# A change to a kernel

A Trainium2 kernel in raw Bass. Each change is traced through the code before it is run; then its result is given, and at the end why.

## The inputs

The reference program's inputs, by name, type and shape:

~~~text
x: float32 [16, 128, 128]
ctx_1024: float32 [16, 128, 128]
fside_Bx16xSxS2_0: float32 [16, 16, 128, 128]
L0_xattn_Wq: float32 [128, 128]
L0_xattn_bq: float32 [128]
L0_xattn_Wk: float32 [128, 128]
L0_xattn_bk: float32 [128]
L0_xattn_Wv: float32 [128, 128]
L0_xattn_bv: float32 [128]
L0_xattn_Wo: float32 [128, 128]
L0_xattn_bo: float32 [128]
L0_ffn_ln1_g: float32 [128]
L0_ffn_ln1_b: float32 [128]
L0_ffn_ln2_g: float32 [128]
L0_ffn_ln2_b: float32 [128]
L0_ffn_wq: float32 [128, 128]
L0_ffn_bq: float32 [128]
L0_ffn_wk: float32 [128, 128]
L0_ffn_bk: float32 [128]
L0_ffn_wv: float32 [128, 128]
L0_ffn_bv: float32 [128]
L0_ffn_wo: float32 [128, 128]
L0_ffn_bo: float32 [128]
L0_ffn_gate_w: float32 [128, 8]
L0_ffn_gate_b: float32 [8]
L0_ffn_w1: float32 [8, 128, 512]
L0_ffn_b1: float32 [8, 512]
L0_ffn_w2: float32 [8, 512, 128]
L0_ffn_b2: float32 [8, 128]
~~~

## The kernel

This version passes the check below. Parts that the changes do not touch are left out, as marked.

~~~python
import numpy as np
from contextlib import ExitStack
import concourse.bass as bass
from concourse import mybir
B, S, D = 16, 128, 128
NH, HD = 16, 8
E, F = 8, 512
FC = F // 128
EPS = 1e-5
SCALE = HD ** -0.5
G = 4
NG = NH // G
PAIR = 2 * S
NPAIR = B // 2
UNROLL = 4
NT = 3
ROWS = NT * NT * HD
KROWS = 96
VC = 32
MASKED = -1e30
TR = D // HD
TQ = S // TR
TILE = 128
NTILES = B * S // TILE + E - 1
TBUF = 4
WIDTH = 2 * D + 1
SELF, CROSS, FFN = 0, 1, 2
PERM_M = NG + 1
def wait(eng, sem, value, apart=None):
    if not isinstance(value, int) or value > 0:
        eng.wait_ge(sem, value)
        if apart is not None and not isinstance(value, int):
            eng.sem_inc(apart, 1)
class Step:
    def __init__(self, eng, layer, t):
        fixed = isinstance(t, int)
        snap = (lambda v: v) if fixed else eng.snap
        self.layer, self.t = layer, t
# ... lines 39 to 41 left out
    def batch(self, k):
        return self.first + (B * self.layer + k)
    def group(self, k, g):
        return self.groups + (B * NG * self.layer + k * NG + g)
    def maxuse(self, k, g):
        return self.maxes + (B * PERM_M * (self.layer - 1) + k * PERM_M + g)
    def pair(self, j):
        return self.t * 2 + (NPAIR * self.layer + j)
    def turn(self, j):
        return self.t + (NPAIR // 2 * self.layer + j // 2)
def ahead(eng, st, j, last, count):
    if not last or j < count:
        return st, j
    return (Step(eng, st.layer + 1, 0), j - count) if st.layer < FFN else None
def build(nc, a, out):
    f32, bf16, i32 = mybir.dt.float32, mybir.dt.bfloat16, mybir.dt.int32
    ALU, ACT, AX = mybir.AluOpType, mybir.ActivationFunctionType, mybir.AxisListType
    ctx = ExitStack()
    with ctx:
        def sb(name, shape, dt=f32):
            return ctx.enter_context(nc.sbuf_tensor(name, shape, dt))
        def sem(name):
            return ctx.enter_context(nc.semaphore(name))
        x_sb = sb("x_sb", [128, B, D])
        y_sb = sb("y_sb", [128, B, D])
        xn = sb("xn", [128, 2, 2, D])
# ... lines 68 to 79 left out
        rows_out = bias_in[:].rearrange("p a h k -> p (a h k)")[:, 0:B * WIDTH].rearrange("p (b w) -> p b w", w=WIDTH)
# ... lines 81 to 99 left out
        cols = sb("cols", [128, 8])
        xbq_scaled = sb("xbq_scaled", [128, 1])
        rows = sb("rows", [128, 4, D])
        gate_w = sb("gate_w", [128, E])
# ... lines 104 to 108 left out
        hn2T = sb("hn2T", [128, B * S])
        logits = sb("logits", [128, B, E])
# ... lines 111 to 116 left out
        before = sb("before", [128, 128])
# ... lines 118 to 134 left out
        def stack_tail(i):
            return stack[64:KROWS, i, :, :, :].rearrange("p w h k -> p (w h k)").bitcast(f32)
        pb = ctx.enter_context(nc.psum_tensor("prep_bank", [128, 512], f32))
        fb = ctx.enter_context(nc.psum_tensor("finish_bank", [128, 512], f32))
        sbk = [ctx.enter_context(nc.psum_tensor(f"score_bank{i}", [128, G * S], f32)) for i in range(2)]
        mbk = [ctx.enter_context(nc.psum_tensor(f"max_bank{i}", [128, G * S], f32)) for i in range(2)]
        obk = [ctx.enter_context(nc.psum_tensor(f"out_bank{i}", [128, NG * S], f32)) for i in range(2)]
        scratch = nc.dram_tensor("parts_scratch", (2, 2, NT, HD, NH, PAIR), bf16, kind="Internal").ap()
        row_elems = NH * PAIR
        routed = nc.dram_tensor("routed_rows", (NTILES * TILE, WIDTH), f32, kind="Internal").ap()
        WRITES, READS = 2 * 16, (NT + 1) * 16
# ... lines 146 to 164 left out
        s_xn = sem("xn_ready")
        s_t = sem("transposed")
# ... lines 167 to 175 left out
        s_v = sem("v_ready")
# ... lines 177 to 180 left out
        s_e = sem("scores_ready")
# ... lines 182 to 191 left out
        s_res = sem("residual_done")
        s_g = sem("gate_products")
        s_hn2 = sem("hn2T_ready")
        s_copied = sem("rows_copied")
        s_rr = sem("rows_summed")
# ... lines 197 to 209 left out
        s_midp = sem("hidden_transposed")
        s_midT = sem("midT_ready")
        s_dn = sem("expert_output")
        s_moe_out = sem("moe_ready")
        s_sum = sem("tile_summed")
        P_CREDIT, PV_CREDIT, OEV_CREDIT, OTR_CREDIT, RES_CREDIT, MFREE_CREDIT = 2, 4, 2, 2, 1, 2
        SUM_CREDIT, COPY_CREDIT, HN2_CREDIT, MIDT_CREDIT, DN_CREDIT = 2, 2, 1, 1, 1
        block = ctx.enter_context(nc.Block())
        def steps(eng, layer, slot):
            def body(t, last):
                st = Step(eng, layer, t)
                for k in range(UNROLL):
                    slot(st, k, last)
            with eng.Fori(0, B // UNROLL - 1) as t:
                body(t, False)
            body(B // UNROLL - 1, True)
# ... lines 226 to 232 left out
        def due(s, k, ahead):
            return 0 <= s + ahead < NTILES if isinstance(s, int) else True
        @block.sync
        def _(sp):
            xr = a["x"].rearrange("b s d -> s b d")
            sp.dma_start(x_sb[:, 0:UNROLL, :], xr[:, 0:UNROLL, :]).then_inc(s_x[0], 16)
            sp.dma_start(x_sb[:, UNROLL:B, :], xr[:, UNROLL:B, :]).then_inc(s_x[1], 16)
            for k in wx:
                sp.dma_start(wx[k][:], a["w_" + k]).then_inc(s_w, 16)
            sp.dma_start(wxo[:].rearrange("p d n -> p (d n)"),
                         bass.AP(tensor=a["w_xo"].tensor, offset=a["w_xo"].offset,
                                 ap=[[0, TQ], [HD * D, TR], [1, HD * D]])).then_inc(s_w, 16)
            sp.dma_start(cols[:], a["cols"]).then_inc(s_w, 16)
            for i, k in enumerate(("xbv", "xbo", "fbv", "fbo")):
                sp.dma_start(rows[:, i, :], a[k].partition_broadcast(128)).then_inc(s_w, 16)
            sp.dma_start(gate_w[:], a["gate_w"]).then_inc(s_w, 16)
            sp.dma_start(gate_b[:], a["gate_b"].partition_broadcast(128)).then_inc(s_w, 16)
            def write_parts(st, j):
# ... lines 251 to 293 left out
            def slot(st, k, last):
                j = k // 2
                pair_next, pair_after = ahead(sp, st, j + 1, last, 2), ahead(sp, st, j + 2, last, 2)
                if st.layer == SELF and last and k == 0:
                    for i in range(2):
                        load_ctx(Step(sp, CROSS, 0), i)
                if st.layer == CROSS and k % 2 == 0 and not last:
                    load_ctx(st, j + 2)
                if k % 2 == 0 and pair_next:
                    read_stack(*pair_next)
                if st.layer == SELF and last and k == 1:
                    load_bias(Step(sp, CROSS, 0), 2)
                if st.layer == CROSS and not (last and k >= 1):
                    load_bias(st, k + 3)
                if k % 2 == 1 and pair_after:
                    write_parts(*pair_after)
# ... lines 310 to 319 left out
            def load_values(i, buf):
                wait(sp, s_xT, i + (1 - TBUF))
                sp.dma_start(tile_xn[:, buf, :], routed[bass.ds(i * TILE, TILE), 0:D]).then_inc(s_values[buf], 16)
            def load_residuals(i, buf):
                wait(sp, s_stored[buf], (i - buf) * (16 // TBUF))
                sp.dma_start(tile_res[:, buf, :], routed[bass.ds(i * TILE, TILE), D:WIDTH]).then_inc(s_residuals[buf], 16)
# ... lines 326 to 341 left out
        def _(pool):
# ... lines 343 to 355 left out
            def constants_of_layers():
                pool.wait_ge(s_pool_const, 4)
                nc.gpsimd.affine_select(out=pick[:], in_=pick[:], compare_op=ALU.not_equal, fill=1.0, base=0,
                                        pattern=[[-1, NH], [0, S]], channel_multiplier=1).then_inc(s_pool_const, 1)
                nc.gpsimd.affine_select(out=in_block[:], in_=in_block[:], compare_op=ALU.is_ge, fill=0.0, base=0,
                                        pattern=[[-TR, TQ]], channel_multiplier=1).then_inc(s_pool_const, 1)
                nc.gpsimd.affine_select(out=before[:], in_=before[:], compare_op=ALU.is_gt, fill=0.0, base=0,
                                        pattern=[[1, 128]], channel_multiplier=-1).then_inc(s_pool_const, 1)
                pool.wait_ge(s_pool_const, 7)
                nc.gpsimd.affine_select(out=pick[:], in_=pick[:], compare_op=ALU.not_equal, fill=1.0, base=-NH,
                                        pattern=[[-1, NH], [0, S]], channel_multiplier=1).then_inc(s_pool_const, 1)
                nc.gpsimd.affine_select(out=in_block[:], in_=in_block[:], compare_op=ALU.is_ge, fill=0.0, base=TR - 1,
                                        pattern=[[TR, TQ]], channel_multiplier=-1).then_inc(s_pool_const, 1)
                nc.gpsimd.iota(expert_no[:], pattern=[[1, E]], base=0, channel_multiplier=0,
                               allow_small_or_imprecise_dtypes=True).then_inc(s_pool_const, 1)
                nc.gpsimd.iota(tile_ends[:], pattern=[[TILE, B]], base=0, channel_multiplier=0,
                               allow_small_or_imprecise_dtypes=True).then_inc(s_pool_const, 1)
                nc.gpsimd.iota(tile_no[:], pattern=[[1, NTILES]], base=0, channel_multiplier=0,
                               allow_small_or_imprecise_dtypes=True).then_inc(s_pool_const, 1)
                nc.gpsimd.iota(filler[:].bitcast(i32)[:, 2 * D:WIDTH], pattern=[[0, 1]], base=B * S,
                               channel_multiplier=1).then_inc(s_pool_const, 1)
            def inverse_deviation(norm_no):
                wait(pool, s_mv, norm_no * 2 + 2, s_apart_pool)
                nc.gpsimd.tensor_scalar(vareps[:], meanvar[:, :, 1], EPS, None, ALU.add).then_inc(s_ve, 1)
                wait(pool, s_ve, norm_no + 1)
                nc.gpsimd.tensor_tensor(rstd[:], vareps[:], minus_half[:], ALU.pow).then_inc(s_rstd, 1)
            def norm_no(st, j):
                return st.pair(j) if st.layer < FFN else (st.t * 4 + (2 * NPAIR + 2 * j))
            def start_pair(st, j):
                inverse_deviation(norm_no(st, j))
                if st.layer == FFN:
                    inverse_deviation(norm_no(st, j) + 1)
                if st.layer != SELF:
                    wait(pool, s_xn, st.pair(j) * 2 + 2)
                    res = x_sb if st.layer == CROSS else y_sb
                    row = rows[:, 1 if st.layer == CROSS else 3, :]
                    for s in range(2):
                        r = res[:, st.first + (2 * j + s), :]
                        last = nc.gpsimd.tensor_tensor(r, r, row, ALU.add)
                    last.then_inc(s_resbias, 1)
            def low_parts(st, j):
                i = j % 2
                n = 1 if st.layer == SELF else 2
                wait(pool, s_mid, st.pair(j) + 1)
                nc.gpsimd.tensor_tensor(parts[:, i, 2, 0:n, :], rest[:, 0:n, :], parts[:, i, 1, 0:n, :],
                                        ALU.subtract).then_inc(s_lo, 1)
            def self_values(st, j):
                wait(pool, s_xn, st.pair(j) * 2 + 2)
                for s in range(2):
                    wait(pool, s_pv, (st.pair(j) * 2 - 2) * NG + PV_CREDIT, s_apart_pool)
                    nc.gpsimd.tensor_copy(vaug[:, (2 * j + s) % UNROLL, :, 0:HD],
                                          xn[:, j % 2, s, :].rearrange("p (d h) -> p h d", d=HD)).then_inc(s_v, 1)
            z = Step(pool, SELF, 0)
            start_pair(z, 0)
            low_parts(z, 0)
            pool.wait_ge(s_dve_const, 1)
            start_pair(z, 1)
            self_values(z, 0)
            low_parts(z, 1)
            constants_of_layers()
            pool.wait_ge(s_w, 16 * 15)
            def slot(st, k, last):
                j = k // 2
                pair_after = ahead(pool, st, j + 2, last, 2)
                if k % 2 == 0 and pair_after:
                    start_pair(*pair_after)
                if k % 2 == 1:
                    if st.layer == SELF and not (last and j == 1):
                        self_values(st, j + 1)
                    if pair_after:
                        low_parts(*pair_after)
            for layer in (SELF, CROSS, FFN):
                steps(pool, layer, slot)
            pool.wait_ge(s_e, 2 * B * NG)
            nc.gpsimd.iota(rows_out.bitcast(i32)[:, :, 2 * D], pattern=[[S, B]], base=0,
                           channel_multiplier=1).then_inc(s_rr, 1)
            with pool.Fori(0, NPAIR) as t:
                inverse_deviation(t + 4 * NPAIR)
                nc.gpsimd.tensor_tensor(rows_out[:, bass.ds(t * 2, 2), D:2 * D], x_sb[:, bass.ds(t * 2, 2), :],
                                        y_sb[:, bass.ds(t * 2, 2), :], ALU.add).then_inc(s_rr, 1)
            pool.wait_ge(s_fill, 16)
            pool.wait_ge(s_rr, NPAIR + 1)
            pool.wait_ge(s_copied, NPAIR + COPY_CREDIT)
            pool.wait_ge(s_route, 1)
            for n in range(B):
                nc.gpsimd.indirect_dma_start(
                    out=routed, out_offset=bass.IndirectOffsetOnAxis(ap=position_i[:, n:n + 1], axis=0),
                    in_=rows_out[:, n, :], in_offset=None).then_inc(s_routed, 16)
            def store_tile(i, buf):
                wait(pool, s_sum, i + (1 + SUM_CREDIT), s_apart_pool)
                nc.gpsimd.indirect_dma_start(
                    out=out.rearrange("b s d -> (b s) d"),
# ... lines 448 to 456 left out
        def _(pe):
            def mm(o, lhsT, rhs, start=True, stop=True, **kw):
                return nc.tensor.matmul(o, lhsT, rhs, start=start, stop=stop, **kw)
            def tr(o, src, stop=True):
                return nc.tensor.matmul(o, src, ident[:], start=True, stop=stop, is_transpose=True)
            def transposes(st, j):
                i = j % 2
                wait(pe, s_xn, st.pair(j) * 2 + 2)
                if st.layer == SELF:
                    wait(pe, s_r1, st.pair(j))
                elif st.layer == CROSS:
                    wait(pe, s_ctx[i], st.t * 16 + (j // 2 * 16 + 16))
                for s in range(2):
                    last = tr(pb[:, s * S:(s + 1) * S], xn[:, i, s, :])
                if st.layer == CROSS:
                    for s in range(2):
                        last = tr(pb[:, PAIR + s * S:PAIR + (s + 1) * S], ctx_in[:, i, s, :])
                last.then_inc(s_t, 1)
            def qk_products(st, j):
                i, key_side = j % 2, 1 if st.layer == CROSS else 0
                wq, wk = ("xq", "xk") if st.layer == CROSS else ("fq", "fk")
                wait(pe, s_hT, st.pair(j) + 1 - NPAIR)
                mm(pb[:, 0:PAIR], wx[wq][:], hT[:, i, 0, :])
                mm(pb[:, PAIR:2 * PAIR], wx[wk][:], hT[:, i, key_side, :]).then_inc(s_qkp, 1)
            def v_products(st, j):
                i, key_side = j % 2, 1 if st.layer == CROSS else 0
                wv = wx["xv" if st.layer == CROSS else "fv"]
                for s in range(2):
                    last = mm(pb[:, s * S:(s + 1) * S], hT[:, i, key_side, s * S:(s + 1) * S], wv[:])
                last.then_inc(s_vp, 1)
            def score_maxes(st, k, g):
                wait(pe, s_mfree, st.maxuse(k, g) + (1 - 2 + MFREE_CREDIT))
                if g == 0:
                    wait(pe, s_stack[k // 2 % 2], st.turn(k // 2) * READS + READS)
                i, s, bank = k // 2 % 2, k % 2, mbk[(k * PERM_M + g) % 2]
                for h in range(G):
                    last = mm(bank[:, h * S:(h + 1) * S],
                              stack[:, i, 0, g * G + h, s * S:(s + 1) * S], stack[:, i, 1, g * G + h, s * S:(s + 1) * S])
                last.then_inc(s_mp, 1)
# ... lines 496 to 500 left out
            def scores(st, k, g):
                i, s, bank = k // 2 % 2, k % 2, sbk[g % 2]
                wait(pe, s_p, st.group(k, g) + (1 - 2 + P_CREDIT))
                if g == 0:
                    wait(pe, s_stack[i], st.turn(k // 2) * READS + READS)
                    if st.layer == CROSS:
                        wait(pe, s_bias[k % 4], (st.t + k // 4) * 32 + 32)
                    if st.layer != SELF:
                        wait(pe, s_mfree, st.maxuse(k, NG) + (1 + MFREE_CREDIT))
                for h in range(G):
                    o, head = bank[:, h * S:(h + 1) * S], g * G + h
                    q = stack[:, i, 0, head, s * S:(s + 1) * S]
                    key = stack[:, i, 1, head, s * S:(s + 1) * S]
                    if st.layer == SELF:
                        mm(o, identb[:], causal[:], stop=False)
                    elif st.layer == CROSS:
                        tr(o, bias_in[:, k % 4, head, :], stop=False)
                    last = mm(o, key, q, start=st.layer == FFN, stop=st.layer == SELF)
                    if st.layer != SELF:
                        last = mm(o, pick[:, head, :], maxT[:, k % 2, :], start=False)
                last.then_inc(s_e, 1)
# ... lines 522 to 530 left out
            def out_transposed(st, k):
                wait(pe, s_oevac, st.batch(k) + (1 + OEV_CREDIT))
                wait(pe, s_res, st.batch(k) + (1 - 1 + RES_CREDIT))
                for g in range(NG):
                    last = tr(fb[:, g * S:(g + 1) * S], outT[:, k % 2, g * S:(g + 1) * S])
                last.then_inc(s_otr, 1)
            def attention_transposed(st, k):
                wait(pe, s_att, st.batch(k) + 1)
                tr(fb[:, 0:S], att[:]).then_inc(s_atr, 1)
            def out_projected(st, k):
                if st.layer == CROSS:
                    wait(pe, s_att, st.batch(k) + 1)
                    for d in range(HD):
                        last = mm(fb[:, 0:D], att_sel[:, d, :, :].rearrange("p h t -> p (h t)"), wxo[:, d, :],
                                  start=d == 0, stop=d == HD - 1)
                    last.then_inc(s_oproj, 1)
                else:
                    wait(pe, s_attT, st.batch(k) + (1 - 2 * B))
                    mm(fb[:, 0:D], attT[:], wx["fo"][:]).then_inc(s_oproj, 1)
            pe.sem_inc(s_pv, PV_CREDIT)
            pe.sem_inc(s_otr, OTR_CREDIT)
            pe.sem_inc(s_dn, DN_CREDIT)
            pe.wait_ge(s_ident, 6)
            def next_transposes(st, k, last):
                j = k // 2
                if st.layer != SELF:
                    wait(pe, s_v, st.batch(2 * (j + 1)))
                elif last and j == 0:
                    wait(pe, s_r1, NPAIR)
                elif last:
                    wait(pe, s_qk, 1)
                transposes(*ahead(pe, st, j + 2, last, 2))
            z = Step(pe, SELF, 0)
            transposes(z, 0)
            transposes(z, 1)
            pe.wait_ge(s_dve_const, 2)
            scores(z, 0, 0)
            scores(z, 0, 1)
            pe.wait_ge(s_pool_const, 8)
            pe.wait_ge(s_dve_const, 4)
            pe.wait_ge(s_w, 16 * 15)
            def slot(st, k, last):
                j = k // 2
                full = st.layer != SELF
                batch_next, batch_after = ahead(pe, st, k + 1, last, UNROLL), ahead(pe, st, k + 2, last, UNROLL)
                pair_next, pair_after = ahead(pe, st, j + 1, last, 2), ahead(pe, st, j + 2, last, 2)
                maxes_next = batch_next and batch_next[0].layer != SELF
                maxes_after = batch_after and batch_after[0].layer != SELF
                add_outputs(st, k, 0)
                if maxes_next:
                    score_maxes(*batch_next, 3)
                scores(st, k, 2)
                add_outputs(st, k, 1)
                scores(st, k, 3)
                if maxes_next:
                    max_transposed(*batch_next)
                add_outputs(st, k, 2)
                if batch_next:
                    scores(*batch_next, 0)
                add_outputs(st, k, 3)
                if batch_next and st.layer != CROSS:
                    scores(*batch_next, 1)
                if maxes_after and k % 2 == 1:
                    score_maxes(*batch_after, 0)
                out_transposed(st, k)
                early = st.layer == CROSS and pair_after[0].layer == CROSS
                if k % 2 == 0 and early:
                    next_transposes(st, k, last)
                if st.layer == CROSS:
                    scores(*batch_next, 1)
                if maxes_after and k % 2 == 0:
                    score_maxes(*batch_after, 0)
                if maxes_after:
                    score_maxes(*batch_after, 1)
                if k % 2 == 0 and pair_after and not early:
                    next_transposes(st, k, last)
                if k % 2 == 0 and early:
                    qk_products(*pair_after)
                if k % 2 == 1 and pair_next and pair_next[0].layer != SELF:
                    held = pair_after or pair_next
                    wait(pe, s_qk, held[0].pair(held[1]) + (1 - NPAIR))
                    v_products(*pair_next)
                if st.layer == FFN:
                    attention_transposed(st, k)
                if maxes_after:
                    score_maxes(*batch_after, 2)
                if k % 2 == 0 and not early and pair_after and pair_after[0].layer != SELF:
                    qk_products(*pair_after)
                if full:
                    out_projected(st, k)
            for layer in (SELF, CROSS, FFN):
                steps(pe, layer, slot)
            pe.wait_ge(s_v, 3 * B)
            pe.wait_ge(s_res, 3 * B + RES_CREDIT)
            with pe.Fori(0, NPAIR // 2) as t:
                for i in range(2):
                    pe.wait_ge(s_xn, t * 4 + (3 * B + 2 + 2 * i))
                    pe.wait_ge(s_hn2, t * 2 + (i + HN2_CREDIT))
                    for s in range(2):
                        last = tr(pb[:, s * S:(s + 1) * S], xn[:, i, s, :])
                    last.then_inc(s_t, 1)
            pe.wait_ge(s_hn2, NPAIR + HN2_CREDIT)
            for n in range(B):
                last = mm(fb[:, n * E:(n + 1) * E], hn2T[:, n * S:(n + 1) * S], gate_w[:])
            last.then_inc(s_g, 1)
            pe.wait_ge(s_onehot, 1)
            mm(fb[:, 0:B * E], before[:], onehot[:].rearrange("p b e -> p (b e)"))
            mm(fb[:, B * E:2 * B * E], ones[:], onehot[:].rearrange("p b e -> p (b e)")).then_inc(s_rank, 1)
            def expert(i):
                return pe.value_load(tile_expert_i[0:1, i:i + 1] if isinstance(i, int)
                                     else tile_expert_i[0:1, bass.ds(i, 1)], min_val=0, max_val=E - 1)
            def tile_transposed(i, k):
                wait(pe, s_values[k % TBUF], (i - k % TBUF) * (16 // TBUF) + 16)
                wait(pe, s_tT, i - 1)
                tr((pb, fb)[k % 2][:, 0:S], tile_xn[:, k % TBUF, :]).then_inc(s_xT, 1)
            def hidden(i, k):
                e = expert(i)
                wait(pe, s_tT, i + 1)
                wait(pe, s_mid2, i - 1)
                mm(sbk[k % 2][:], hn2T_tile[:, k % 2, :], w1[:, bass.ds(e, 1), :].rearrange("p o f -> p (o f)")).then_inc(s_up, 1)
            def hidden_transposed(i, k):
                wait(pe, s_mid2, i + 1)
                wait(pe, s_midT, i + (1 - 2 + MIDT_CREDIT))
                for c in range(FC):
                    last = tr(mbk[k % 2][:, c * S:(c + 1) * S], mid[:, k % 2, c * 128:(c + 1) * 128])
                last.then_inc(s_midp, 1)
            def expert_output(i, k):
                e = expert(i)
                wait(pe, s_midT, i + (1 + MIDT_CREDIT))
                wait(pe, s_moe_out, i + (1 - 2 + SUM_CREDIT))
                for c in range(FC):
                    last = mm(obk[k % 2][:, 0:D], midT[:, k % 2, c * S:(c + 1) * S],
# ... lines 663 to 680 left out
        def _(act):
            def take_hT(st, j):
                i = j % 2
                wait(act, s_t, st.pair(j) + 1)
                wait(act, s_vp, st.pair(j) - NPAIR - 1)
                if st.layer == CROSS:
                    nc.scalar.copy(hT[:, i, :, :].rearrange("p a k -> p (a k)"), pb[:]).then_inc(s_hT, 1)
                else:
                    nc.scalar.activation(hT[:, i, 0, :], pb[:, 0:PAIR], ACT.Identity,
                                         bias=cols[:, 5:6], scale=cols[:, 4:5]).then_inc(s_hT, 1)
            def take_qk(st, j):
                wait(act, s_qkp, st.pair(j) + 1 - NPAIR)
                wait(act, s_r1, st.pair(j))
                if st.layer == CROSS:
                    nc.scalar.activation(qk[:, 0, :], pb[:, 0:PAIR], ACT.Identity, bias=xbq_scaled[:], scale=SCALE)
                    nc.scalar.activation(qk[:, 1, :], pb[:, PAIR:2 * PAIR], ACT.Identity,
                                         bias=cols[:, 1:2], scale=1.0).then_inc(s_qk, 1)
                else:
                    nc.scalar.activation(qk[:, 0, :], pb[:, 0:PAIR], ACT.Identity, bias=cols[:, 2:3], scale=1.0)
                    nc.scalar.activation(qk[:, 1, :], pb[:, PAIR:2 * PAIR], ACT.Identity,
                                         bias=cols[:, 3:4], scale=1.0).then_inc(s_qk, 1)
            def high_parts(st, j):
                i = j % 2
                wait(act, s_wr[i], st.turn(j) * WRITES)
                if st.layer == SELF:
                    wait(act, s_t, st.pair(j) + 1)
                    nc.scalar.copy(parts[:, i, 0, 0, :], pb[:, 0:PAIR]).then_inc(s_hi, 1)
                else:
                    wait(act, s_qk, st.pair(j) + 1 - NPAIR)
                    nc.scalar.copy(parts[:, i, 0, :, :], qk[:]).then_inc(s_hi, 1)
            def middle_parts(st, j):
                i, n = j % 2, 1 if st.layer == SELF else 2
                wait(act, s_r1, st.pair(j) + 1)
                nc.scalar.copy(parts[:, i, 1, 0:n, :], rest[:, 0:n, :]).then_inc(s_mid, 1)
            def exponentials(st, k, g):
                wait(act, s_e, st.group(k, g) + 1)
                wait(act, s_pv, st.group(k, g) + (1 - 4 + PV_CREDIT))
                nc.scalar.activation(probs[:, g, :], sbk[g % 2][:], ACT.Exp,
                                     scale=1.0 if st.layer == CROSS else SCALE).then_inc(s_p, 1)
            def take_out(st, k):
                wait(act, s_pv, st.group(k, NG) + PV_CREDIT)
                wait(act, s_otr, st.batch(k) + (1 - 2 + OTR_CREDIT))
                nc.scalar.copy(outT[:, k % 2, :], obk[k % 2][:]).then_inc(s_oevac, 1)
            def take_attT(st, k):
                wait(act, s_atr, st.batch(k) + (1 - 2 * B))
                nc.scalar.copy(attT[:], fb[:, 0:S]).then_inc(s_attT, 1)
            act.sem_inc(s_p, P_CREDIT)
            act.sem_inc(s_oevac, OEV_CREDIT)
            act.sem_inc(s_copied, COPY_CREDIT)
            act.sem_inc(s_hn2, HN2_CREDIT)
            act.sem_inc(s_midT, MIDT_CREDIT)
            act.wait_ge(s_ident, 4)
            nc.scalar.copy(stack_tail(0), zero[64:KROWS, :].to_broadcast([KROWS - 64, 2 * NH * PAIR // 2])).then_inc(s_zero[0], 1)
            z = Step(act, SELF, 0)
            for j in range(2):
                high_parts(z, j)
                middle_parts(z, j)
            for g in range(NG // 2):
                exponentials(z, 0, g)
            act.wait_ge(s_w, 16 * 15)
            act.wait_ge(s_dve_const, 5)
            def slot(st, k, last):
                batch_next = ahead(act, st, k + 1, last, UNROLL)
                pair_after = ahead(act, st, k // 2 + 2, last, 2)
                exponentials(st, k, 2)
                exponentials(st, k, 3)
                if k % 2 == 1 and pair_after:
                    middle_parts(*pair_after)
                if batch_next:
                    exponentials(*batch_next, 0)
                take_out(st, k)
                early = st.layer == CROSS and pair_after[0].layer == CROSS
                if k % 2 == 0 and early:
                    take_hT(*pair_after)
                if batch_next:
                    exponentials(*batch_next, 1)
                if k % 2 == 0 and pair_after and not early:
                    if pair_after[0].layer == SELF:
                        high_parts(*pair_after)
                    else:
                        take_hT(*pair_after)
                if st.layer == FFN:
                    take_attT(st, k)
                if k % 2 == 0 and pair_after and pair_after[0].layer != SELF:
                    take_qk(*pair_after)
                    high_parts(*pair_after)
            for layer in (SELF, CROSS, FFN):
                steps(act, layer, slot)
            act.wait_ge(s_e, 2 * B * NG)
            with act.Fori(0, NPAIR // 2) as t:
                for i in range(2):
                    n = act.snap(t * 2 + i)
                    act.wait_ge(s_xn, n * 2 + (3 * B + 2))
                    nc.scalar.copy(rows_out[:, bass.ds(n * 2, 2), 0:D], xn[:, i, :, :]).then_inc(s_copied, 1)
                    act.wait_ge(s_t, n + (3 * NPAIR + 1))
                    nc.scalar.activation(hn2T[:, bass.ds(n * PAIR, PAIR)], pb[:, 0:PAIR], ACT.Identity,
                                         bias=cols[:, 7:8], scale=cols[:, 6:7]).then_inc(s_hn2, 1)
            def take_tile(i, k):
                act.wait_ge(s_xT, i + 1)
                wait(act, s_up, i - 1)
                nc.scalar.activation(hn2T_tile[:, k % 2, :], (pb, fb)[k % 2][:, 0:S], ACT.Identity,
                                     bias=cols[:, 7:8], scale=cols[:, 6:7]).then_inc(s_tT, 1)
            def rectify(i, k):
                act.wait_ge(s_midp, i + 1)
                wait(act, s_dn, i + (1 - 2 + DN_CREDIT))
                nc.scalar.activation(midT[:, k % 2, :], mbk[k % 2][:], ACT.Relu).then_inc(s_midT, 1)
            take_tile(0, 0)
# ... lines 788 to 795 left out
        def _(dve):
# ... lines 797 to 804 left out
            def norm_no(st, j):
                return st.pair(j) if st.layer < FFN else (st.t * 4 + (2 * NPAIR + 2 * j))
            def row_stats(src, no):
                wait(dve, s_rstd, no, s_apart_dve)
                for s in range(2):
                    last = nc.vector.bn_stats(stats[:, s, :], src(s))
                last.then_inc(s_stats, 1)
                wait(dve, s_stats, no + 1, s_apart_dve)
                for s in range(2):
                    nc.vector.bn_aggr(meanvar[:, s, :], stats[:, s, :]).then_inc(s_mv, 1)
            def normalise(dst, src, no, sem_done):
                wait(dve, s_mv, no * 2 + 2)
                wait(dve, s_rstd, no + 1)
                for s in range(2):
                    nc.vector.tensor_scalar(dst(s), src(s), meanvar[:, s, 0:1], rstd[:, s:s + 1],
                                            ALU.subtract, ALU.mult).then_inc(sem_done, 1)
            def x_rows(st, j):
                return lambda s: x_sb[:, st.first + (2 * j + s), :]
            def y_rows(st, j):
                return lambda s: y_sb[:, st.first + (2 * j + s), :]
            def xn_rows(j, layer=FFN):
                if layer == SELF:
                    return lambda s: xn[:, j % 2, s, :].rearrange("p (d h) -> p h d", d=HD)
                return lambda s: xn[:, j % 2, s, :]
# ... lines 829 to 832 left out
            def norm_between(st, j):
                if st.layer == FFN:
                    no = norm_no(st, j)
                    normalise(y_rows(st, j), x_rows(st, j), no, s_y)
                    wait(dve, s_y, st.first + (2 * j + 2))
                    row_stats(y_rows(st, j), no + 1)
            def norm_rows(st, j):
                no = norm_no(st, j) + (1 if st.layer == FFN else 0)
                src = y_rows(st, j) if st.layer == FFN else x_rows(st, j)
                wait(dve, s_t, st.pair(j) - 1)
                if st.layer == SELF or st.layer == CROSS and isinstance(st.t, int) and j < 2:
                    wait(dve, s_v, (st.pair(j) - 1) * 2)
                if st.layer == SELF:
                    rows_in = src
                    src = lambda s: rows_in(s).rearrange("p (h d) -> p h d", d=HD)
                normalise(xn_rows(j, st.layer), src, no, s_xn)
# ... lines 849 to 865 left out
            def row_maxes(st, k, g):
                bank = mbk[(k * PERM_M + g) % 2]
                if st.layer == CROSS and g == 0:
                    wait(dve, s_bias[k % 4], (st.t + k // 4) * 32 + 32)
                wait(dve, s_mp, st.maxuse(k, g) + 1, s_apart_dve)
                if st.layer == CROSS:
                    for h in range(G):
                        head = g * G + h
                        last = nc.vector.tensor_tensor_reduce(
                            out=bank[:, h * S:(h + 1) * S], in0=bank[:, h * S:(h + 1) * S], in1=bias_in[:, k % 4, head, :], scale=1.0,
                            scalar=-3.0e38, op0=ALU.add, op1=ALU.max, accum_out=rowmax[:, head:head + 1])
                else:
                    last = nc.vector.tensor_reduce(rowmax[:, g * G:(g + 1) * G],
                                                   bank[:].rearrange("p (h k) -> p h k", h=G), AX.X, ALU.max)
                last.then_inc(s_mfree, 1)
# ... lines 881 to 892 left out
            def attention(st, k):
                wait(dve, s_otr, st.batch(k) + (1 + OTR_CREDIT))
                o = fb[:].rearrange("p (h c) -> p h c", c=VC)
                nc.vector.reciprocal(rowsum_inv[:], o[:, :, HD]).then_inc(s_inv, 1)
                wait(dve, s_inv, st.batch(k) + 1)
                if st.layer == CROSS:
                    nc.vector.tensor_tensor(inv_sel[:], rowsum_inv[:].unsqueeze(2).to_broadcast([128, NH, TQ]),
                                            in_block[:].unsqueeze(1).to_broadcast([128, NH, TQ]),
                                            ALU.mult).then_inc(s_invsel, 1)
                    wait(dve, s_invsel, st.batch(k) + (1 - B))
                    nc.vector.tensor_tensor(
                        att_sel[:], o[:, :, 0:HD].rearrange("p h d -> p d h").unsqueeze(3).to_broadcast([128, HD, NH, TQ]),
                        inv_sel[:].unsqueeze(1).to_broadcast([128, HD, NH, TQ]), ALU.mult).then_inc(s_att, 1)
                    return
                nc.vector.tensor_tensor(att[:].rearrange("p (h d) -> p h d", d=HD), o[:, :, 0:HD],
                                        rowsum_inv[:].unsqueeze(2).to_broadcast([128, NH, HD]),
                                        ALU.mult).then_inc(s_att, 1)
                if st.layer == SELF:
                    wait(dve, s_att, st.batch(k) + 1)
                    r = x_sb[:, st.first + k, :]
                    nc.vector.tensor_tensor(r, r, att[:], ALU.add).then_inc(s_res, 1)
            def residual(st, k):
                res = x_sb if st.layer == CROSS else y_sb
                if k % 2 == 0:
                    wait(dve, s_resbias, st.pair(k // 2) + (1 - NPAIR))
                wait(dve, s_oproj, st.batch(k) + (1 - B))
                r = res[:, st.first + k, :]
                nc.vector.tensor_tensor(r, fb[:, 0:D], r, ALU.add).then_inc(s_res, 1)
            z = Step(dve, SELF, 0)
            norm_stats(z, 0)
# ... lines 923 to 930 left out
            dve.wait_ge(s_w, 16 * 15)
            nc.vector.tensor_scalar(xbq_scaled[:], cols[:, 0:1], SCALE, None, ALU.mult).then_inc(s_dve_const, 1)
            nc.vector.memset(maxparts[:], 0.0).then_inc(s_dve_const, 1)
            nc.vector.memset(ones[:], 1.0).then_inc(s_dve_const, 1)
            nc.vector.memset(prefix[:], 0.0).then_inc(s_chain, 1)
            nc.vector.memset(starts[:], 0.0).then_inc(s_chain, 1)
            dve.wait_ge(s_x[1], 16)
            dve.wait_ge(s_pool_const, 13)
            def slot(st, k, last):
                j = k // 2
                batch_next, batch_after = ahead(dve, st, k + 1, last, UNROLL), ahead(dve, st, k + 2, last, UNROLL)
                pair_next, pair_after = ahead(dve, st, j + 1, last, 2), ahead(dve, st, j + 2, last, 2)
                maxes_next = batch_next and batch_next[0].layer != SELF
                maxes_after = batch_after and batch_after[0].layer != SELF
                normalised = pair_after if k % 2 == 0 else None
                if maxes_next:
                    row_maxes(*batch_next, 3)
                    max_parts(*batch_next)
                if normalised:
                    norm_stats(*normalised)
                if k % 2 == 1 and pair_after:
                    first_rest(*pair_after)
                if maxes_next:
                    take_maxT(*batch_next)
                if normalised:
                    norm_between(*normalised)
                    if normalised[0].layer != FFN:
                        norm_rows(*normalised)
                if maxes_after and k % 2 == 1:
                    row_maxes(*batch_after, 0)
                attention(st, k)
                if normalised and normalised[0].layer == FFN:
                    norm_rows(*normalised)
                if maxes_after and k % 2 == 0:
                    row_maxes(*batch_after, 0)
                if maxes_after:
                    row_maxes(*batch_after, 1)
                if k % 2 == 1 and pair_next and pair_next[0].layer != SELF:
                    take_values(*pair_next)
                if maxes_after:
                    row_maxes(*batch_after, 2)
                if st.layer != SELF:
                    residual(st, k)
            for layer in (SELF, CROSS, FFN):
                if layer != SELF:
                    wait(dve, s_res, B * layer + RES_CREDIT)
                steps(dve, layer, slot)
            dve.wait_ge(s_res, 3 * B + RES_CREDIT)
            with dve.Fori(0, NPAIR // 2) as t:
                for i in range(2):
                    n = dve.snap(t * 2 + i)
                    rows_of = lambda s: y_sb[:, n * 2 + s, :]
                    row_stats(rows_of, n + 4 * NPAIR)
                    dve.wait_ge(s_t, n + (3 * NPAIR - 1))
                    dve.wait_ge(s_copied, n + (1 - 2 + COPY_CREDIT))
                    normalise(xn_rows(i), rows_of, n + 4 * NPAIR, s_xn)
            chain = [3]
            def link(ins):
                chain[0] += 1
                ins.then_inc(s_chain, 1)
                dve.wait_ge(s_chain, chain[0])
            over_b = lambda t: t.unsqueeze(1).to_broadcast([128, B, E])
            over_e = lambda t: t.unsqueeze(2).to_broadcast([128, B, E])
            dve.wait_ge(s_g, 1)
            link(nc.vector.tensor_tensor(logits[:], fb[:, 0:B * E].rearrange("p (b e) -> p b e", e=E),
                                         over_b(gate_b[:]), ALU.add))
            link(nc.vector.tensor_reduce(best[:], logits[:], AX.X, ALU.max))
            link(nc.vector.tensor_tensor(is_best[:], logits[:], over_e(best[:]), ALU.is_equal))
            link(nc.vector.scalar_tensor_tensor(out=place[:], in0=is_best[:], scalar=-float(E), in1=over_b(expert_no[:]),
                                                op0=ALU.mult, op1=ALU.add))
            link(nc.vector.tensor_reduce(first_best[:], place[:], AX.X, ALU.min))
            nc.vector.scalar_tensor_tensor(
                out=onehot[:], in0=over_e(first_best[:]), scalar=float(E), in1=over_b(expert_no[:]),
                op0=ALU.add, op1=ALU.is_equal).then_inc(s_onehot, 1)
            dve.wait_ge(s_rank, 1)
            half_b, half_e = B // 2, E // 2
# ... lines 1007 to 1036 left out
            def expert(i):
                return dve.value_load(tile_expert_i[0:1, i:i + 1] if isinstance(i, int)
                                      else tile_expert_i[0:1, bass.ds(i, 1)], min_val=0, max_val=E - 1)
# ... lines 1040 to 1064 left out
def kernel(**inputs):
# ... lines 1066 to 1083 left out
    aps = {k: nc.dram_tensor("in_" + k, v.shape, mybir.dt.from_np(v.dtype), kind="ExternalInput").ap()
           for k, v in arrays.items()}
    out = nc.dram_tensor("out", (B, S, D), mybir.dt.float32, kind="ExternalOutput").ap()
# ... lines 1087 to 1090 left out
~~~

## The check

Each version is built for the chip and then run in the instruction-level simulator with its race detector on. The run must end, and the outputs must be finite and agree with the reference within bounds. A version can fail by a data race, a semaphore race, a deadlock, NaN or inf, wrong values, a read of memory that it has not written, or a refusal by the build. The simulator fills memory that was never written with NaN and refuses most reads of bytes that still belong to an earlier tile.

## Change 1, to the kernel above

~~~diff
--- before.py
+++ after.py
@@ -53,6 +53,11 @@
     if not last or j < count:
         return st, j
     return (Step(eng, st.layer + 1, 0), j - count) if st.layer < FFN else None
+LAST_NORMS = [(0, 1), (2, 3), (4, 5), (6,)]
+LEFT = NPAIR - 1
+def last_norms(st, k, last):
+    pairs = LAST_NORMS[k] if st.layer == FFN and last else ()
+    return pairs[:1], pairs[1:]
 def build(nc, a, out):
     f32, bf16, i32 = mybir.dt.float32, mybir.dt.bfloat16, mybir.dt.int32
     ALU, ACT, AX = mybir.AluOpType, mybir.ActivationFunctionType, mybir.AxisListType
@@ -213,7 +218,7 @@
         s_moe_out = sem("moe_ready")
         s_sum = sem("tile_summed")
         P_CREDIT, PV_CREDIT, OEV_CREDIT, OTR_CREDIT, RES_CREDIT, MFREE_CREDIT = 2, 4, 2, 2, 1, 2
-        SUM_CREDIT, COPY_CREDIT, HN2_CREDIT, MIDT_CREDIT, DN_CREDIT = 2, 2, 1, 1, 1
+        SUM_CREDIT, MIDT_CREDIT, DN_CREDIT = 2, 1, 1
         block = ctx.enter_context(nc.Block())
         def steps(eng, layer, slot):
             def body(t, last):
@@ -414,9 +419,21 @@
             low_parts(z, 1)
             constants_of_layers()
             pool.wait_ge(s_w, 16 * 15)
+            def last_norm(pair):
+                inverse_deviation(pair + 4 * NPAIR)
+                two = slice(2 * pair, 2 * pair + 2)
+                nc.gpsimd.tensor_tensor(rows_out[:, two, D:2 * D], x_sb[:, two, :], y_sb[:, two, :],
+                                        ALU.add).then_inc(s_rr, 1)
             def slot(st, k, last):
                 j = k // 2
                 pair_after = ahead(pool, st, j + 2, last, 2)
+                early, late = last_norms(st, k, last)
+                if early and k == 0:
+                    pool.wait_ge(s_e, 2 * B * NG)
+                    nc.gpsimd.iota(rows_out.bitcast(i32)[:, :, 2 * D], pattern=[[S, B]], base=0,
+                                   channel_multiplier=1).then_inc(s_rr, 1)
+                for pair in early + late:
+                    last_norm(pair)
                 if k % 2 == 0 and pair_after:
                     start_pair(*pair_after)
                 if k % 2 == 1:
@@ -426,16 +443,10 @@
                         low_parts(*pair_after)
             for layer in (SELF, CROSS, FFN):
                 steps(pool, layer, slot)
-            pool.wait_ge(s_e, 2 * B * NG)
-            nc.gpsimd.iota(rows_out.bitcast(i32)[:, :, 2 * D], pattern=[[S, B]], base=0,
-                           channel_multiplier=1).then_inc(s_rr, 1)
-            with pool.Fori(0, NPAIR) as t:
-                inverse_deviation(t + 4 * NPAIR)
-                nc.gpsimd.tensor_tensor(rows_out[:, bass.ds(t * 2, 2), D:2 * D], x_sb[:, bass.ds(t * 2, 2), :],
-                                        y_sb[:, bass.ds(t * 2, 2), :], ALU.add).then_inc(s_rr, 1)
+            last_norm(LEFT)
             pool.wait_ge(s_fill, 16)
             pool.wait_ge(s_rr, NPAIR + 1)
-            pool.wait_ge(s_copied, NPAIR + COPY_CREDIT)
+            pool.wait_ge(s_copied, NPAIR)
             pool.wait_ge(s_route, 1)
             for n in range(B):
                 nc.gpsimd.indirect_dma_start(
@@ -560,6 +571,16 @@
                 elif last:
                     wait(pe, s_qk, 1)
                 transposes(*ahead(pe, st, j + 2, last, 2))
+            def last_norm(pair):
+                pe.wait_ge(s_xn, 2 * (3 * NPAIR + pair) + 2)
+                for s in range(2):
+                    last = tr(pb[:, s * S:(s + 1) * S], xn[:, pair % 2, s, :])
+                last.then_inc(s_t, 1)
+            def gate(pair):
+                pe.wait_ge(s_hn2, pair + 1)
+                for n in (2 * pair, 2 * pair + 1):
+                    last = mm(pb[:, PAIR + n * E:PAIR + (n + 1) * E], hn2T[:, n * S:(n + 1) * S], gate_w[:])
+                last.then_inc(s_g, 1)
             z = Step(pe, SELF, 0)
             transposes(z, 0)
             transposes(z, 1)
@@ -592,6 +613,13 @@
                     scores(*batch_next, 1)
                 if maxes_after and k % 2 == 1:
                     score_maxes(*batch_after, 0)
+                early_norm, late_norm = last_norms(st, k, last)
+                for pair in early_norm:
+                    if pair == 0:
+                        pe.wait_ge(s_v, 2 * (3 * NPAIR - 1))
+                    else:
+                        gate(pair - 1)
+                    last_norm(pair)
                 out_transposed(st, k)
                 early = st.layer == CROSS and pair_after[0].layer == CROSS
                 if k % 2 == 0 and early:
@@ -609,6 +637,8 @@
                 if k % 2 == 1 and pair_next and pair_next[0].layer != SELF:
                     held = pair_after or pair_next
                     wait(pe, s_qk, held[0].pair(held[1]) + (1 - NPAIR))
+                    for pair in early_norm:
+                        pe.wait_ge(s_hn2, pair + 1)
                     v_products(*pair_next)
                 if st.layer == FFN:
                     attention_transposed(st, k)
@@ -618,21 +648,15 @@
                     qk_products(*pair_after)
                 if full:
                     out_projected(st, k)
+                for pair in late_norm:
+                    gate(pair - 1)
+                    if k == 1:
+                        pe.wait_ge(s_v, 2 * 3 * NPAIR)
+                    last_norm(pair)
             for layer in (SELF, CROSS, FFN):
                 steps(pe, layer, slot)
-            pe.wait_ge(s_v, 3 * B)
-            pe.wait_ge(s_res, 3 * B + RES_CREDIT)
-            with pe.Fori(0, NPAIR // 2) as t:
-                for i in range(2):
-                    pe.wait_ge(s_xn, t * 4 + (3 * B + 2 + 2 * i))
-                    pe.wait_ge(s_hn2, t * 2 + (i + HN2_CREDIT))
-                    for s in range(2):
-                        last = tr(pb[:, s * S:(s + 1) * S], xn[:, i, s, :])
-                    last.then_inc(s_t, 1)
-            pe.wait_ge(s_hn2, NPAIR + HN2_CREDIT)
-            for n in range(B):
-                last = mm(fb[:, n * E:(n + 1) * E], hn2T[:, n * S:(n + 1) * S], gate_w[:])
-            last.then_inc(s_g, 1)
+            last_norm(LEFT)
+            gate(LEFT)
             pe.wait_ge(s_onehot, 1)
             mm(fb[:, 0:B * E], before[:], onehot[:].rearrange("p b e -> p (b e)"))
             mm(fb[:, B * E:2 * B * E], ones[:], onehot[:].rearrange("p b e -> p (b e)")).then_inc(s_rank, 1)
@@ -726,8 +750,6 @@
                 nc.scalar.copy(attT[:], fb[:, 0:S]).then_inc(s_attT, 1)
             act.sem_inc(s_p, P_CREDIT)
             act.sem_inc(s_oevac, OEV_CREDIT)
-            act.sem_inc(s_copied, COPY_CREDIT)
-            act.sem_inc(s_hn2, HN2_CREDIT)
             act.sem_inc(s_midT, MIDT_CREDIT)
             act.wait_ge(s_ident, 4)
             nc.scalar.copy(stack_tail(0), zero[64:KROWS, :].to_broadcast([KROWS - 64, 2 * NH * PAIR // 2])).then_inc(s_zero[0], 1)
@@ -739,6 +761,13 @@
                 exponentials(z, 0, g)
             act.wait_ge(s_w, 16 * 15)
             act.wait_ge(s_dve_const, 5)
+            def last_norm(pair):
+                i = pair % 2
+                act.wait_ge(s_xn, 2 * (3 * NPAIR + pair) + 2)
+                nc.scalar.copy(rows_out[:, 2 * pair:2 * pair + 2, 0:D], xn[:, i, :, :]).then_inc(s_copied, 1)
+                act.wait_ge(s_t, pair + (3 * NPAIR + 1))
+                nc.scalar.activation(hn2T[:, pair * PAIR:(pair + 1) * PAIR], pb[:, 0:PAIR], ACT.Identity,
+                                     bias=cols[:, 7:8], scale=cols[:, 6:7]).then_inc(s_hn2, 1)
             def slot(st, k, last):
                 batch_next = ahead(act, st, k + 1, last, UNROLL)
                 pair_after = ahead(act, st, k // 2 + 2, last, 2)
@@ -759,22 +788,21 @@
                         high_parts(*pair_after)
                     else:
                         take_hT(*pair_after)
+                early_norm, late_norm = last_norms(st, k, last)
+                for pair in early_norm:
+                    if pair == 0:
+                        act.wait_ge(s_e, 2 * B * NG)
+                    last_norm(pair)
                 if st.layer == FFN:
                     take_attT(st, k)
+                for pair in late_norm:
+                    last_norm(pair)
                 if k % 2 == 0 and pair_after and pair_after[0].layer != SELF:
                     take_qk(*pair_after)
                     high_parts(*pair_after)
             for layer in (SELF, CROSS, FFN):
                 steps(act, layer, slot)
-            act.wait_ge(s_e, 2 * B * NG)
-            with act.Fori(0, NPAIR // 2) as t:
-                for i in range(2):
-                    n = act.snap(t * 2 + i)
-                    act.wait_ge(s_xn, n * 2 + (3 * B + 2))
-                    nc.scalar.copy(rows_out[:, bass.ds(n * 2, 2), 0:D], xn[:, i, :, :]).then_inc(s_copied, 1)
-                    act.wait_ge(s_t, n + (3 * NPAIR + 1))
-                    nc.scalar.activation(hn2T[:, bass.ds(n * PAIR, PAIR)], pb[:, 0:PAIR], ACT.Identity,
-                                         bias=cols[:, 7:8], scale=cols[:, 6:7]).then_inc(s_hn2, 1)
+            last_norm(LEFT)
             def take_tile(i, k):
                 act.wait_ge(s_xT, i + 1)
                 wait(act, s_up, i - 1)
@@ -936,6 +964,13 @@
             nc.vector.memset(starts[:], 0.0).then_inc(s_chain, 1)
             dve.wait_ge(s_x[1], 16)
             dve.wait_ge(s_pool_const, 13)
+            def last_stats(pair):
+                dve.wait_ge(s_res, 2 * B + 2 * pair + (2 + RES_CREDIT))
+                row_stats(lambda s: y_sb[:, 2 * pair + s, :], 4 * NPAIR + pair)
+            def last_rows(pair):
+                dve.wait_ge(s_t, 3 * NPAIR + pair - 1)
+                wait(dve, s_copied, pair - 1)
+                normalise(xn_rows(pair), lambda s: y_sb[:, 2 * pair + s, :], 4 * NPAIR + pair, s_xn)
             def slot(st, k, last):
                 j = k // 2
                 batch_next, batch_after = ahead(dve, st, k + 1, last, UNROLL), ahead(dve, st, k + 2, last, UNROLL)
@@ -956,9 +991,18 @@
                     norm_between(*normalised)
                     if normalised[0].layer != FFN:
                         norm_rows(*normalised)
+                early_norm, late_norm = last_norms(st, k, last)
+                for pair in early_norm:
+                    last_stats(pair)
                 if maxes_after and k % 2 == 1:
                     row_maxes(*batch_after, 0)
+                for pair in early_norm:
+                    last_rows(pair)
+                for pair in late_norm:
+                    last_stats(pair)
                 attention(st, k)
+                for pair in late_norm:
+                    last_rows(pair)
                 if normalised and normalised[0].layer == FFN:
                     norm_rows(*normalised)
                 if maxes_after and k % 2 == 0:
@@ -975,15 +1019,8 @@
                 if layer != SELF:
                     wait(dve, s_res, B * layer + RES_CREDIT)
                 steps(dve, layer, slot)
-            dve.wait_ge(s_res, 3 * B + RES_CREDIT)
-            with dve.Fori(0, NPAIR // 2) as t:
-                for i in range(2):
-                    n = dve.snap(t * 2 + i)
-                    rows_of = lambda s: y_sb[:, n * 2 + s, :]
-                    row_stats(rows_of, n + 4 * NPAIR)
-                    dve.wait_ge(s_t, n + (3 * NPAIR - 1))
-                    dve.wait_ge(s_copied, n + (1 - 2 + COPY_CREDIT))
-                    normalise(xn_rows(i), rows_of, n + 4 * NPAIR, s_xn)
+            last_stats(LEFT)
+            last_rows(LEFT)
             chain = [3]
             def link(ins):
                 chain[0] += 1
@@ -991,8 +1028,8 @@
                 dve.wait_ge(s_chain, chain[0])
             over_b = lambda t: t.unsqueeze(1).to_broadcast([128, B, E])
             over_e = lambda t: t.unsqueeze(2).to_broadcast([128, B, E])
-            dve.wait_ge(s_g, 1)
-            link(nc.vector.tensor_tensor(logits[:], fb[:, 0:B * E].rearrange("p (b e) -> p b e", e=E),
+            dve.wait_ge(s_g, NPAIR)
+            link(nc.vector.tensor_tensor(logits[:], pb[:, PAIR:PAIR + B * E].rearrange("p (b e) -> p b e", e=E),
                                          over_b(gate_b[:]), ALU.add))
             link(nc.vector.tensor_reduce(best[:], logits[:], AX.X, ALU.max))
             link(nc.vector.tensor_tensor(is_best[:], logits[:], over_e(best[:]), ALU.is_equal))
~~~

### Trace

1. The diff in order.
 - `LAST_NORMS`, `LEFT = 7`, `last_norms`: pairs early and late in the last FFN body.
 - Credits: `COPY_CREDIT` and `HN2_CREDIT` go, with their `sem_inc` lines.
 - Pool: `last_norm` touches meanvar, rstd, `rows_out`, s_rr. The iota moves to k = 0; the s_copied wait becomes 8.
 - PE: `last_norm` writes pb 0:256 and increments s_t. `gate` writes pb from 256 and increments s_g. Waits on s_v and s_hn2 are added; the tail loop and the fb gate products go.
 - ACT: `last_norm` reads xn and pb, writes `rows_out` and hn2T, increments s_copied and s_hn2.
 - DVE: `last_stats` and `last_rows` replace the loop. The logits read moves to pb after s_g >= 8.

2. Schedule. In the last FFN body k = 0 gives early (0,), late (1,). k = 1 gives (2,), (3,). k = 2 gives (4,), (5,). k = 3 gives (6,), (). Pair 7 follows the loops. All four compute engines visit pairs 0 to 7 in that order.

3. Are the rows final when `last_stats` reads y_sb? Pair 0 waits s_res >= 32+0+3 = 35, which is 32 earlier residuals, two FFN ones and the credit. Pair 6 at k = 3 waits 47, met by `residual` of batch 13 at k = 1. Pair 7 waits 49 after the loop. No residual waited for is behind its wait in the DVE stream.

4. Norm counters. Earlier norms number 8+8+16 = 32. Pair 0 uses number 32: s_rstd 32, then s_stats 33, s_mv 66, s_rstd 33. Pair 3 uses 35: s_mv 72. Pair 7 uses 39: s_mv 80. Pool's `inverse_deviation(pair + 32)` waits the same numbers. DVE puts `last_rows(0)` before `last_stats(1)`, so meanvar and rstd serve one pair at a time. Each chain is matched.

5. xn slots. `last_rows(0)` waits s_t >= 23, so the transposes of FFN pair 6 are done with slot 0. `last_rows(1)` waits 24, for FFN pair 7. `last_rows(2)` waits 25 and s_copied >= 1, which are the two readers of pair 0. `last_rows(7)` waits 30 and 6, covering pair 5. PE and ACT wait s_xn >= 50 for pair 0 and 64 for pair 7; 48 increments came before. Both readers of each slot are covered without the credits.

6. `rows_out` aliases `bias_in`. ACT and Pool both wait s_e >= 128 at k = 0 before their first write. That covers all CROSS scores, which wait for the maxima through s_mfree, and so the CROSS bias reads of DVE too. Columns 0:128, 128:256 and 256 have separate writers. Pool's sum follows s_mv, so y_sb is final. Whether an omitted view shares these bytes cannot be seen in the printed lines.

7. pb at k = 0. Before `last_norm(0)`, PE waits s_v >= 46, so values of FFN pair 6 have been taken. The `v_products` slot before it waited s_qk >= 16, so the last qk products were read. `gate(0)` waits s_hn2 >= 1 and writes columns 256:272; only then does `last_norm(1)` overwrite 0:256. Each product is a single start/stop matmul, and the Trainium skill's PSUM page says the start flag clears bits and leaves data, so the stored logits survive later transposes.

8. pb at k = 1. `gate(1)` waits s_hn2 >= 2, then `last_norm(2)` runs. PE waits s_hn2 >= 3 before `v_products` of pair 7 writes 0:256. Late, `gate(2)` waits only s_hn2 >= 3, already met, and the wait s_v >= 48 stands after it. Can `gate(2)` write pb columns 288:304 while DVE's `take_values` reads pb? The intervening PE waits are s_att of batch 13, s_mfree for the first maxima use of batch 15, and s_attT of batch 13. On DVE those come from work ahead of `take_values`. None orders that read before `gate(2)`. The bytes differ but the bank is one, which the PSUM page calls a collision between engines if simultaneous. The body of `take_values` is omitted, so its exact read is not printed. This stays a possible conflict, dependent on timing.

9. pb between pairs 6 and 7. `last_norm(7)` on PE has no s_hn2 wait in front of it. Does it overwrite pair 6 before ACT reads it? ACT runs `last_norm(6)` before `take_attT` of batch 15, ACT's queue is FIFO, and PE's last `out_projected` waits s_attT for that batch. The activation that reads pb therefore precedes PE's pair 7 transposes.

10. How many gate products are issued? The only calls on PE are `gate(pair - 1)` in `early_norm` for nonzero pairs, `gate(pair - 1)` in `late_norm`, and `gate(LEFT)`.
 - k = 0: late pair 1 gives gate(0).
 - k = 1: gate(1), gate(2).
 - k = 2: gate(3), gate(4).
 - k = 3: early pair 6 gives gate(5); late is empty.
 - After the loops: `last_norm(LEFT)`, then `gate(LEFT)`, which is gate(7).

 gate(6) is absent. `gate(7)` covers only n = 14 and 15, so batches 12 and 13 have no logits.

11. Consequence for s_g. Each `gate` increments it once, with `last.then_inc(s_g, 1)`. The total is six in the loop plus one after, 7. DVE executes `dve.wait_ge(s_g, NPAIR)`, which needs 8. The old single increment was removed, and no credit line for s_g is printed. Is another increment behind that wait? PE goes on to `pe.wait_ge(s_onehot, 1)`, which DVE raises only after its chain of logits operations, itself behind the s_g wait. PE waits for DVE and DVE for PE, on every schedule. Pool also stays at `s_route`, on the routing side of that chain.

12. Remaining places. Pool's s_rr reaches 1+8 = 9 = `NPAIR + 1`, and s_copied reaches 8. `last_norm(7)` on ACT waits s_t >= 32, which PE supplies. The new fb writes behind s_onehot need no separate s_res wait, since DVE raises s_onehot after its last residual. Operands are legal: PE writes PSUM, ACT and DVE read it, Pool touches only SBUF.

13. Weighing. The `gate(2)` bank overlap at k = 1 comes earlier in the program but depends on timing and on an omitted reader. The missing gate(6) leaves s_g at 7 against a wait for 8 whatever the timing. The forecast is a hang after the attention layers, with DVE at s_g and PE at s_onehot; a bank-conflict report is the lesser alternative.

Verdict before the run: it deadlocks (chance of passing: 2 in 100).

### Result

The version failed with a data race.

~~~text
PsumBankConflict: PSUM bank conflict (core 0): PE WRITE(prep_bank) and the earlier DVE READ(prep_bank) both use PSUM bank 0, partitions 0-31, and nothing orders them: the earlier instruction is DVE instruction #1101 and engine PE is only synchronized with DVE instructions through #1096.
Prior Instruction I-6397 : DVE TensorTensor out=[dt.float32@vaug_set+1536:[[2048, 128], [32, 16], [1, 8]]] in=[dt.float32@prep_bank_set+128:[[512, 128], [1, 128]], dt.float32@rows_set+256:[[512, 128], [1, 128]]] op=AluOpType.add  update:S[v_ready]++1
Current Instruction I-3582 :  PE Matmult wait:S[hn2T_ready]>=3 out=[dt.float32@prep_bank_set+288:[[512, 128], [1, 8]]] in=[dt.float32@gate_w_set:[[8, 128], [1, 8]], dt.float32@hn2T_set+512:[[2048, 128], [1, 128]]] start_tensor_calc=True stop_tensor_calc=True tile_size=(128, 128) tile_position=(0, 0) 
~~~

## Trying a fix

Step 8 found it: I-3582, `gate(2)` at column 288, against I-6397, `take_values` reading `prep_bank`; PE knows DVE through #1096, not #1101. The `s_v` wait must precede `gate(2)`. Steps 10 and 11 add the missing `gate(6)`, restored before `last_norm(LEFT)`.

~~~diff
--- before.py
+++ after.py
@@ -650,10 +650,11 @@
                     out_projected(st, k)
                 for pair in late_norm:
-                    gate(pair - 1)
                     if k == 1:
                         pe.wait_ge(s_v, 2 * 3 * NPAIR)
+                    gate(pair - 1)
                     last_norm(pair)
             for layer in (SELF, CROSS, FFN):
                 steps(pe, layer, slot)
+            gate(LEFT - 1)
             last_norm(LEFT)
             gate(LEFT)
~~~

Waiting for `s_v` to reach 48 puts the last value read before `gate(2)`; PE already made that wait one call later, and nothing DVE does first needs that product, so no new cycle arises. `gate(6)` waits for `s_hn2` 7, raised by ACT without PE's tail, and brings `s_g` to 8. All sixteen batches then have logits. The remaining risk is an alias of `rows_out` or `hn2T` in left-out lines; a pass is likely. Chance of passing: 88 in 100.

The patched version passed the check.

The run confirms the order and the counts together: no conflict was reported and the run ended. The patched version was not run on a chip. Neither of its two edits was tested alone. The patch cures both faults and keeps the early norms; it gives up only `gate(2)` ahead of the `s_v` wait, which `last_norm(3)` needed anyway. Naming `take_values` as the reader rests on a left-out body, though `v_ready` in the message supports it.

## Why change 1 failed

The Trainium skill's PSUM page gives the rule: two engines on one bank and quadrant must be ordered, whatever the address. Before the change PE passed `pe.wait_ge(s_v, 3 * B)` ahead of its tail writes to `pb`, and the gate products went to `fb`. By that page a chip is harmed if the accesses overlap in time: `PSUM_COLLISION` and wrong data in the read. Whether they overlap was not run.

The trace in hindsight. Step 8 found the pair, and its finding that no printed wait orders it stands. It then called this "a possible conflict, dependent on timing", and step 13 ranked it below the missing `gate(6)`. That took the check to depend on an overlap in time; the race detector asks whether anything orders the two, so the lack of a wait was decisive.

That a DVE read was pending could be inferred from printed code: `v_products` leaves its result in `pb`, DVE calls `take_values` for that pair, and the `s_v` wait protects `last_norm(3)` just below. PE also meets this write before the wait for `s_onehot` at which step 11 has it stop.

Steps 10 and 11 hold by the arithmetic: seven `gate` calls against a wait for 8. That hang was not run, because the conflict stopped the run first; the patched version adds `gate(LEFT - 1)`, so it lacks the fault.

To carry over. When TensorE writes are moved into a PSUM bank that another engine still reads or writes, check that the wait covering that access stands before the first write to the same bank and quadrant, even at disjoint columns. Rank an unordered pair that the race detector must meet ahead of a later hang.
